# A change to a kernel

A Trainium2 kernel in raw Bass. Each change is traced through the code before it is run; then its result is given, and at the end why.

## The inputs

The reference program's inputs, by name, type and shape:

~~~text
x: float32 [4, 256, 256]
itok_BxS_13_99985: int32 [4, 256]
ctx_2048: float32 [4, 256, 256]
L0_attn_Wq: float32 [256, 256]
L0_attn_Wk: float32 [256, 256]
L0_attn_Wv: float32 [256, 256]
L0_attn_Wo: float32 [256, 256]
L0_attn_Wg1: float32 [256, 16]
L0_attn_Wg2: float32 [16, 256]
L0_attn_norm_weight: float32 [256]
L0_ffn_conv_w: float32 [256, 2]
L0_ffn_Wq: float32 [256, 128]
L0_ffn_Wk: float32 [256, 128]
L0_ffn_Wv: float32 [256, 256]
L0_ffn_Wg: float32 [256, 256]
L0_ffn_router_w: float32 [16, 16, 2]
L0_ffn_Wout: float32 [256, 256]
~~~

## The kernel

This version passes the check below. Parts that the changes do not touch are left out, as marked.

~~~python
from contextlib import ExitStack
import numpy as np
import concourse.bass as bass
from concourse import mybir
ALU = mybir.AluOpType
ACT = mybir.ActivationFunctionType
AX = mybir.AxisListType
F32 = mybir.dt.float32
I32 = mybir.dt.int32
P = 128
B, S, D = 4, 256, 256
TILES = B * S // P
KT = D // P
H, HD = 16, 16
HK = 8
L = B
# ... lines 17 to 20 left out
C_IDENT = 0
# ... lines 22 to 27 left out
C_TRIL = C_ROPE2 + L * 2 * HK
C_POW = C_TRIL + L * L * H
C_SLOT = C_POW + 1
C_END = C_SLOT + P
# ... lines 32 to 38 stand in the diff
    c[:, C_IDENT:C_IDENT + P] = np.eye(P)
    c[:, C_CAUSAL:C_CAUSAL + P] = p[None, :] >= p[:, None]
    slope = 2.0 ** (-8.0 * (np.arange(H) + 1.0) / H)
# ... lines 42 to 60 left out
def decoder_block(nc, x, tokens, ctx, wq, wk, wv, wo, wg1, wg2, norm_w, conv_w, fwq, fwk, fwv, fwg, router, fwout,
                  consts, out):
    stack = ExitStack()
    with stack:
        def sb(name, shape, dt=F32):
            return stack.enter_context(nc.sbuf_tensor(name, shape, dt))
        bank = [stack.enter_context(nc.psum_tensor(f"bank{i}", [P, 512], F32)) for i in range(8)]
        made = {}
        def S_(name):
            if name not in made:
                made[name] = stack.enter_context(nc.semaphore(name))
            return made[name]
        con = sb("con", [P, C_END])
        x_sb = sb("x_sb", [P, TILES, D])
# ... lines 75 to 96 left out
        before = sb("before", [P, 2, E - 1, SLOTS])
# ... lines 98 to 102 left out
        f_out = sb("f_out", [P, KT, D])
# ... lines 104 to 114 left out
        probs = sb("probs", [P, 2, H, P])
# ... lines 116 to 124 left out
        stats = sb("stats", [P, 3, 2, 6])
        agg = sb("agg", [P, 3, TILES, 2])
        rstd = sb("rstd", [P, 3, TILES])
        shift = sb("shift", [P, 3, TILES])
# ... lines 129 to 144 left out
        h2 = h1
        prev = qk[:, 1, :].rearrange("p (c k n) -> p c k n", c=2, k=KT)
        after = qx[:, :, :, :, :].rearrange("p b k h n -> p (b k h n)")
        fq = sb("fq", [P, 2, L, P])
        fv = after.rearrange("p (c l n) -> p c l n", c=2, l=L)
        after2 = probs[:, :, :, :].rearrange("p b h n -> p (b h n)")
        prod = after2[:, 0:1280]
        fpv = after2[:, 1280:3840]
        keys = [xT[:, :, :].rearrange("p k n -> p (k n)"), rope_tab[:, :, :, :].rearrange("p f a n -> p (f a n)")]
        fo = w_qk[:, :, :].rearrange("p k n -> p (k n)")
# ... lines 155 to 174 left out
        conv, uT = after4[:, 0, :, :, :], after4[:, 1, :, :, :]
        fT = onT
        x3 = og
        ident = con[:, C_IDENT:C_IDENT + P]
# ... lines 179 to 188 left out
        def heads(ap, e=HD):
            return ap.rearrange("p (h e) -> p h e", e=e)
        def two(ap):
# ... lines 192 to 197 stand in the diff
            return (l + 1) // 2
        def h2_bank(j):
            return 7 if j >= L and j % 2 else 2
# ... lines 201 to 204 left out
        def pair(l):
            return l * (l + 1) // 2
        block = stack.enter_context(nc.Block())
        @block.sync
        def _(eng):
            eng.dma_start(con[:, :], consts).then_inc(S_("consts_in"), 16)
            for g in range(TILES // 2):
# ... lines 212 to 222 left out
            eng.dma_start(f_out[:, :, :], rows(fwout)).then_inc(S_("f_in"), 16)
# ... lines 224 to 244 left out
            def fetch_second(m):
                eng.wait_ge(S_("y_made"), m + 1)
                for s in range(*ITEMS[m]):
# ... lines 248 to 259 left out
            def store_out(j):
                c, b = j // L, j % L
                eng.wait_ge(S_("out_done"), j + 1)
# ... lines 263 to 275 left out
            eng.wait_ge(S_("stored"), 16 * TILES)
        @block.gpsimd
        def _(eng):
# ... lines 279 to 294 left out
            def sine_part(i):
# ... lines 296 to 300 left out
                dst = rsin[:, i % 2, :].rearrange("p (h s d) -> p h s d", s=2, d=HD // 2)
# ... lines 302 to 324 left out
            def turn_keys(back):
                eng.wait_ge(S_("f_in"), 16 * 7)
                dst = f_w2[:, :, D + H:] if back == 1 else f_w3[:, :, (back - 2) * P:(back - 1) * P]
# ... lines 328 to 364 left out
            def attention_round(i):
                if i + 1 < TILES:
# ... lines 367 to 374 left out
            def route_weights(g):
                c, l0, l1 = GROUPS[g]
# ... lines 377 to 392 left out
                eng.tensor_scalar(same[:, 0:n * l1 * H], same[:, 0:n * l1 * H], 2.0, 0.5, ALU.mult, ALU.add)\
                   .then_inc(S_("same"), 1)
                eng.wait_ge(S_("pick"), 2 * g + 1)
                eng.tensor_scalar(pick[:, 0:n * H], pick[:, 0:n * H], 0.5, float(HK) ** -0.5, ALU.add, ALU.mult)\
# ... lines 397 to 399 left out
            def weigh_values(g):
                c, l0, l1 = GROUPS[g]
                eng.wait_ge(S_("fv_copied"), L * c + l1)
                if c:
                    eng.wait_ge(S_("f_o"), 2)
                for l in range(max(l0, 1), l1):
                    eng.wait_ge(S_("amat"), L * c + l + 1)
                    a, n = pair(l), pool_pairs(l)
                    eng.tensor_tensor(fpv[:, a * D:(a + n) * D].rearrange("p (m e) -> p m e", e=HD),
                                      fv[:, c, 0:n, :].rearrange("p m (h e) -> p (m h) e", e=HD),
                                      amat[:, a * H:(a + n) * H].unsqueeze(2).to_broadcast([P, n * H, HD]), ALU.mult)\
                       .then_inc(S_("f_pv_pool"), 1)
            def gate_values(g):
# ... lines 413 to 424 stand in the diff
                        eng.wait_ge(S_("fT_made"), l + 1)
                    s = slice(l * D, (l + 1) * D)
                    eng.tensor_tensor(heads(fgo[:, s]), heads(fn[:, s]),
                                      frs[:, l * H:(l + 1) * H].unsqueeze(2).to_broadcast([P, H, HD]), ALU.mult)\
                       .then_inc(S_("f_gated"), 1)
            def root_of_last(g):
                c, l0, l1 = GROUPS[g]
                for l in range(l0, l1):
                    ln_scale(2, L * c + l)
# ... lines 434 to 477 left out
            ln_scale(1, 1)
            ln_scale(1, 2)
            ln_scale(1, 3)
# ... lines 481 to 515 stand in the diff
            eng.dma_start(w_qk[:, :, 0:D], rows(wq)).then_inc(S_("wqk_in"), 16)
            eng.dma_start(w_qk[:, :, D:2 * D], rows(wk)).then_inc(S_("wqk_in"), 16)
            eng.wait_ge(S_("wg_zeros"), 2)
# ... lines 519 to 530 left out
            def copy_v(i):
# ... lines 532 to 537 left out
                eng.activation(v_sb[:, i % 3, :, 0:HD], heads(bank[1][:, 0:D]), ACT.Copy).then_inc(S_("v_copied"), 1)
            def expand_q(i):
# ... lines 540 to 543 left out
                for n in range(4):
                    eng.activation(qx[:, i % 2, :, n, :], two(bank[2][:, 0:2 * P]), ACT.Copy,
                                   scale=con[:, C_HEAD + n:C_HEAD + n + 1]).then_inc(S_("q_expanded"), 1)
                if i >= L:
                    eng.activation(qp[:, i % 2, :, :], two(bank[2][:, 0:2 * P]), ACT.Copy).then_inc(S_("q_plain"), 1)
            def copy_kT(i):
# ... lines 550 to 552 left out
                eng.activation(kT[:, i % 3, :, :], two(bank[7][:, 0:D]), ACT.Copy).then_inc(S_("kT_copied"), 1)
            def square_o(i):
                eng.wait_ge(S_("gated"), i + 1)
# ... lines 556 to 558 left out
            def scale1(i):
                eng.wait_ge(S_("ln0_shift"), i + 1)
                eng.activation(h1[:, i, :], x1[:, i % 2, :], ACT.Identity, bias=shift[:, 0, i:i + 1],
                               scale=rstd[:, 0, i:i + 1]).then_inc(S_("h1_done"), 1)
            def scale2(j):
                eng.wait_ge(S_("ln1_shift"), j + 1)
                eng.activation(h2[:, j, :], x2[:, j % 2, :], ACT.Identity, bias=shift[:, 1, j:j + 1],
                               scale=rstd[:, 1, j:j + 1]).then_inc(S_("h2_done"), 1)
# ... lines 567 to 570 left out
            def copy_oT(i):
# ... lines 572 to 574 left out
                eng.activation(oT[:, i % 2, :], bank[5][:, :], ACT.Copy).then_inc(S_("oT_copied"), 1)
            def copy_onT(i):
# ... lines 577 to 579 left out
                eng.activation(onT[:, i % 2, :, :], two(bank[6][:, 0:D]), ACT.Copy).then_inc(S_("onT_copied"), 1)
# ... lines 581 to 607 left out
            def copy_xsT(n):
                s0, s1 = ITEMS[n % len(ITEMS)]
                eng.wait_ge(S_("xsT_made"), n + 1)
                if n >= 2:
                    eng.wait_ge(S_("z_made"), n - 1)
                eng.activation(xsT[:, n % 2, :, 0:s1 - s0, :],
                               bank[7][:, :].rearrange("p (k s n) -> p k s n", k=KT, s=2)[:, :, 0:s1 - s0, :], ACT.Copy)\
                   .then_inc(S_("xsT_copied"), 1)
            def silu_z(n):
                s0, s1 = ITEMS[n % len(ITEMS)]
                eng.wait_ge(S_("z_made"), n + 1)
                if n >= 2:
                    eng.wait_ge(S_("activated"), n - 1)
                else:
                    eng.wait_ge(S_("roped"), TILES)
                eng.activation(zsil[:, n % 2, 0:(s1 - s0) * D], bank[0][:, 0:(s1 - s0) * D], ACT.Silu)\
                   .then_inc(S_("z_silu"), 1)
            def copy_ys(n):
                s0, s1 = ITEMS[n % len(ITEMS)]
                eng.wait_ge(S_("y_made"), n + 1)
                if n >= 2:
                    eng.wait_ge(S_(f"ys_stored{(n - 2) % len(ITEMS)}"), 16 * ((n - 2) // len(ITEMS) + 1))
                if n == 0:
                    eng.wait_ge(S_("qkT_made"), TILES)
                    eng.wait_ge(S_("kT_made"), TILES)
                    eng.wait_ge(S_("state_made"), L)
                eng.activation(ys[:, n % 2, 0:(s1 - s0) * D], bank[y_bank(n)][:, 0:(s1 - s0) * D], ACT.Copy)\
                   .then_inc(S_("ys_copied"), 1)
                eng.wait_ge(S_("ys_copied"), n + 1)
                eng.dma_start(ys_d[n // len(ITEMS)][s0 * P:s1 * P, :].rearrange("(s q) d -> q s d", q=P),
                              ys[:, n % 2, 0:(s1 - s0) * D].rearrange("p (s d) -> p s d", d=D))\
                   .then_inc(S_(f"ys_stored{n % len(ITEMS)}"), 16)
            def keep_prev(j):
                eng.wait_ge(S_("conv"), 2 * (j + 1))
                for k in range(KT):
                    eng.activation(prev[:, j % 2, k, :], bank[h2_bank(j)][:, k * P:(k + 1) * P], ACT.Copy,
                                   scale=cw[:, k, 0:1]).then_inc(S_("prev"), 1)
            def silu_conv(j):
                eng.wait_ge(S_("conv"), 2 * (j + 1))
                if j >= 2:
                    eng.wait_ge(S_("f2_made"), j - 1)
                eng.activation(uT[:, j % 2, :, :], conv[:, j % 2, :, :], ACT.Silu).then_inc(S_("uT"), 1)
            def copy_step(j):
                l, c = j % L, j // L
                eng.wait_ge(S_("f2_made"), j + 1)
                eng.activation(fd[:, c, l, :], bank[5][:, D:D + H], ACT.Copy).then_inc(S_("d_copied"), 1)
                eng.activation(th[:, c, l, :], bank[5][:, D:D + H], ACT.Tanh, scale=0.5).then_inc(S_("tanh"), 1)
                if l < 3:
                    eng.activation(keys[c][:, (4 * l + 1) * P:(4 * l + 2) * P], bank[5][:, D + H:D + H + P], ACT.Copy)\
# ... lines 657 to 660 left out
                eng.activation(keys[c][:, 4 * l * P:(4 * l + 1) * P], bank[6][:, 3 * P:4 * P], ACT.Copy)\
                   .then_inc(S_("fk_copied"), 1)
                eng.activation(fv[:, c, l, :], bank[6][:, P:3 * P], ACT.Copy).then_inc(S_("fv_copied"), 1)
                if l < 2:
                    eng.wait_ge(S_("f3_made"), 2 * c + l + 1)
# ... lines 666 to 680 stand in the diff
                eng.wait_ge(S_("fT_made"), L * c + l1)
                if g:
                    eng.wait_ge(S_("fout_made"), L * c + l0)
                n = l1 - l0
                eng.activation(fT[:, 0:n, :, :].rearrange("p l k n -> p (l k n)"), bank[1][:, 0:n * D], ACT.Copy)\
                   .then_inc(S_("fT_copied"), 1)
            def step_in(j):
                silu_conv(j)
# ... lines 689 to 762 left out
            copy_xsT(0)
            silu_z(0)
            copy_ys(0)
            copy_xsT(1)
            silu_z(1)
            copy_ys(1)
            copy_xsT(2)
            silu_z(2)
            copy_ys(2)
            copy_xsT(3)
            silu_z(3)
# ... lines 774 to 836 stand in the diff
            def copy_xT(t):
                eng.wait_ge(S_("xT_made"), t + 1)
                eng.tensor_copy(xT[:, :, t * P:(t + 1) * P], two(bank[x_bank(t)][:, 0:2 * P])).then_inc(S_("xT_copied"), 1)
            chain = [0]
            def link(ins):
                chain[0] += 1
                ins.then_inc(S_("dve_chain"), 1)
                eng.wait_ge(S_("dve_chain"), chain[0])
            def mark_experts():
# ... lines 846 to 849 left out
                eng.tensor_scalar(onehot[:, :, :, 0], ge[:, :, :, 0], -1.0, 1.0, ALU.mult, ALU.add)\
# ... lines 851 to 854 left out
            def place_tokens():
                eng.wait_ge(S_("ranked"), 1)
                rank = bank[6][:, 0:TILES * E].rearrange("p (b c e) -> p b c e", b=B, c=2)
                total = bank[6][:, TILES * E:TILES * E + 2 * E].rearrange("p (c e) -> p c e", c=2)
                link(eng.tensor_scalar(tiles_of[:, :, :], total, 0.0, None, ALU.is_gt))
                for k in range(1, L):
                    link(eng.scalar_tensor_tensor(out=tiles_of[:, :, :], in0=total, scalar=float(k * P),
                                                  in1=tiles_of[:, :, :], op0=ALU.is_gt, op1=ALU.add))
                link(eng.tensor_scalar(first[:, :, 0:1], tiles_of[:, :, 0:1], 0.0, None, ALU.mult))
                for e in range(1, E):
                    link(eng.tensor_tensor(first[:, :, e:e + 1], first[:, :, e - 1:e], tiles_of[:, :, e - 1:e], ALU.add))
                link(eng.scalar_tensor_tensor(out=ranks[:, :, :, :],
                                              in0=first[:, :, :].unsqueeze(1).to_broadcast([P, B, 2, E]),
                                              scalar=float(P), in1=rank, op0=ALU.mult, op1=ALU.add))
                link(eng.tensor_tensor(ranks[:, :, :, :], ranks[:, :, :, :], onehot[:, :, :, :], ALU.mult))
                link(eng.tensor_reduce(pos_f[:, :, :], ranks[:, :, :, :], AX.X, ALU.add))
                eng.tensor_scalar(pos[:, :, :], pos_f[:, :, :], -1.0, None, ALU.add).then_inc(S_("pos"), 1)
# ... lines 872 to 874 left out
                link(eng.tensor_reduce(slot_f[:, :, :], before[:, :, :, :].rearrange("p c e s -> p c s e"), AX.X, ALU.add))
                eng.tensor_copy(slot_e[:, :, :], slot_f[:, :, :]).then_inc(S_("slots_known"), 1)
            def inverse_root(dst, src, n, scale, eps, done):
                v, a = newton[:, 0, 0:n], newton[:, 1, 0:n]
                link(eng.tensor_scalar(v, src, scale, eps, ALU.mult, ALU.add))
                link(eng.tensor_scalar(dst.bitcast(I32), v.bitcast(I32), -0.5, float(0x5f3759df), ALU.mult, ALU.add))
                for step in range(3):
                    link(eng.scalar_tensor_tensor(out=a, in0=v, scalar=-0.5, in1=dst, op0=ALU.mult, op1=ALU.mult))
                    link(eng.tensor_tensor(a, a, dst, ALU.mult))
                    last = eng.scalar_tensor_tensor(out=dst, in0=a, scalar=1.5, in1=dst, op0=ALU.add, op1=ALU.mult)
                    if step < 2:
                        link(last)
                last.then_inc(S_(done), 1)
# ... lines 888 to 901 left out
            def mask_scores(i, g):
# ... lines 903 to 905 left out
                eng.tensor_tensor(probs[:, i % 2, 4 * g:4 * g + 4, :],
                                  bank[3 + g % 2][:, :].rearrange("p (h n) -> p h n", h=4),
                                  causal.unsqueeze(1).to_broadcast([P, 4, P]), ALU.mult).then_inc(S_("probs"), 1)
# ... lines 909 to 914 left out
            def gate_o(i):
# ... lines 916 to 920 left out
                eng.tensor_tensor(heads(og[:, i % 4, :]), heads(bank[1][:, :], 32)[:, :, 0:HD],
                                  heads(gate[:, i, :]), ALU.mult).then_inc(S_("gated"), 1)
# ... lines 923 to 934 left out
            def ln_stats(n, i, xin):
                eng.wait_ge(S_(f"ln{n}_sum"), i + 1)
                eng.bn_stats(stats[:, n, i % 2, :], xin).then_inc(S_(f"ln{n}_bn"), 1)
                eng.wait_ge(S_(f"ln{n}_bn"), i + 1)
                eng.bn_aggr(agg[:, n, i, :], stats[:, n, i % 2, :]).then_inc(S_(f"ln{n}_stats"), 1)
# ... lines 940 to 954 left out
            def centre_values(k):
                eng.wait_ge(S_("wd"), KT)
                link(eng.tensor_reduce(wv_sum[:, k, :], heads(f_w1[:, k, 128:384]), AX.X, ALU.add))
                eng.scalar_tensor_tensor(out=heads(f_w1[:, k, 128:384]),
                                         in0=wv_sum[:, k, :].unsqueeze(2).to_broadcast([P, H, HD]),
                                         scalar=-1.0 / HD, in1=heads(f_w1[:, k, 128:384]),
                                         op0=ALU.mult, op1=ALU.add).then_inc(S_("wv_centred"), 1)
# ... lines 962 to 985 left out
            def activate(n):
                s0, s1 = ITEMS[n % len(ITEMS)]
                eng.wait_ge(S_("z_silu"), n + 1)
                if n >= 2:
                    eng.wait_ge(S_("y_made"), n - 1)
                m = (s1 - s0) * D
                eng.tensor_tensor(aT[:, n % 2, 0:s1 - s0, :, :].rearrange("p s f n -> p (s f n)"), zsil[:, n % 2, 0:m],
                                  bank[0][:, 0:m], ALU.mult).then_inc(S_("activated"), 1)
            def residual2(j):
                eng.wait_ge(S_(f"y_back{j % L}"), 16 * (j // L + 1))
                if j >= 2:
                    eng.wait_ge(S_("h2_done"), j - 1)
                eng.tensor_tensor(x2[:, j % 2, :], yg[:, j % L, :], h1[:, j, :], ALU.add)\
                   .then_inc(S_("ln1_sum"), 1)
                ln_stats(1, j, x2[:, j % 2, :])
            def conv_step(j):
                l = j % L
                eng.wait_ge(S_("h2T_made"), j + 1)
                if j >= 2:
                    eng.wait_ge(S_("uT"), j - 1)
                for k in range(KT):
                    if l == 0:
                        eng.tensor_scalar(conv[:, j % 2, k, :], bank[h2_bank(j)][:, k * P:(k + 1) * P], cw[:, k, 1:2], None, ALU.mult)\
                           .then_inc(S_("conv"), 1)
                    else:
                        eng.wait_ge(S_("prev"), prev_of(j - 1) + k + 1)
                        eng.scalar_tensor_tensor(out=conv[:, j % 2, k, :], in0=bank[h2_bank(j)][:, k * P:(k + 1) * P],
                                                 scalar=cw[:, k, 1:2], in1=prev[:, (j - 1) % 2, k, :],
                                                 op0=ALU.mult, op1=ALU.add).then_inc(S_("conv"), 1)
            def pair_dots(g):
                c, l0, l1 = GROUPS[g]
                eng.wait_ge(S_("fq_copied"), L * c + l1)
                eng.wait_ge(S_("fk_copied"), keys_of(L * c + l1))
                for l in range(l0, l1):
                    a, b = pair(l), pair(l + 1)
                    turned = keys[c][:, l * P:l * P + (l + 1) * 3 * P].rearrange("p (m n) -> p m n", n=3 * P)
                    ins = eng.tensor_tensor(prod[:, a * P:b * P].rearrange("p (m n) -> p m n", n=P),
                                            turned[:, :, 0:P],
                                            fq[:, c, l, :].unsqueeze(1).to_broadcast([P, l + 1, P]), ALU.mult)
                ins.then_inc(S_("f_prod"), 1)
                a, b = pair(l0), pair(l1)
                eng.wait_ge(S_("f_prod"), g + 1)
                eng.tensor_reduce(dots[:, a * H:b * H], heads(prod[:, a * P:b * P], HK), AX.X, ALU.add)\
                   .then_inc(S_("f_dots"), 1)
            def pair_weights(g):
                c, l0, l1 = GROUPS[g]
# ... lines 1032 to 1035 left out
                link(eng.tensor_reduce(cnt[:, 0:n * H].rearrange("p (l h) -> p l h", l=n),
                                       sm.rearrange("p l m h -> p l h m"), AX.X, ALU.add))
# ... lines 1038 to 1042 left out
            def weigh_pairs(g):
                c, l0, l1 = GROUPS[g]
                n = l1 - l0
                wg = wgt[:, 0:n * l1 * H].rearrange("p (l m h) -> p l m h", l=n, m=l1)
                eng.wait_ge(S_("weights"), g + 1)
                eng.wait_ge(S_("f_dots"), g + 1)
                for l in range(l0, l1):
                    a, b = pair(l), pair(l + 1)
                    eng.tensor_tensor(amat[:, a * H:b * H].rearrange("p (m h) -> p m h", h=H),
                                      dots[:, a * H:b * H].rearrange("p (m h) -> p m h", h=H),
                                      wg[:, l - l0, 0:l + 1, :], ALU.mult).then_inc(S_("amat"), 1)
# ... lines 1054 to 1059 stand in the diff
                        if c:
                            eng.wait_ge(S_("f_sq"), 2)
                            eng.wait_ge(S_("f_weighted"), L)
                        a, n, m = 0, 1, 0
                        dst = fo[:, 0:D]
                    else:
                        m = pool_pairs(l)
                        a, n = pair(l) + m, l + 1 - m
                        dst = fpv[:, a * D:(a + n) * D]
                    eng.tensor_tensor(dst.rearrange("p (m e) -> p m e", e=HD),
# ... lines 1070 to 1087 stand in the diff
                eng.tensor_reduce(fvar[:, l0 * H:l1 * H], heads(fsq[:, l0 * D:l1 * D]), AX.X, ALU.add)\
                   .then_inc(S_("f_var"), 1)
            def head_rstd(g0, g1):
                c, l0, l1 = GROUPS[g0][0], GROUPS[g0][1], GROUPS[g1][2]
                s = slice(l0 * H, l1 * H)
                eng.wait_ge(S_("f_var"), g1 + 1)
# ... lines 1094 to 1110 stand in the diff
            copy_xT(3)
            mark_experts()
            copy_xT(4)
# ... lines 1114 to 1198 left out
            residual1(6)
            residual1(7)
            activate(0)
# ... lines 1202 to 1266 stand in the diff
                for k in range(KT):
                    last = eng.transpose(dst[:, k * P:(k + 1) * P], src[:, k * P:(k + 1) * P], ident)
                return last
            def project(dst, lhsT, w):
                for k in range(KT):
                    last = eng.matmul(dst, lhsT[:, k, :], w[:, k, :], start=(k == 0), stop=(k == KT - 1))
                return last
# ... lines 1274 to 1280 left out
            def proj_qk(i):
# ... lines 1282 to 1286 left out
                project(bank[0][:, :], xT[:, :, i * P:(i + 1) * P], w_qk[:, :, :]).then_inc(S_("qk_made"), 1)
            def proj_v(i):
# ... lines 1289 to 1292 left out
                if i >= 3:
                    eng.wait_ge(S_("gated"), i - 2)
                eng.wait_ge(S_("xT_copied"), max(i, 1) + 1)
                project(bank[1][:, 0:D], xT[:, :, i * P:(i + 1) * P], w_v[:, :, :]).then_inc(S_("v_made"), 1)
            def gate_low(c):
# ... lines 1298 to 1301 left out
                for b in range(L):
                    t = L * c + b
                    for k in range(KT):
                        last = eng.matmul(bank[3][32 * (b % 2):32 * (b % 2) + 32, c * D + b // 2 * P:c * D + (b // 2 + 1) * P],
                                          w_g1[:, k, :], xT[:, k, t * P:(t + 1) * P],
                                          start=(k == 0), stop=(k == KT - 1))
                last.then_inc(S_("low_made"), 1)
            def proj_gate(c):
# ... lines 1310 to 1313 left out
                for m in range(2):
                    for half in range(2):
                        rows_ = slice(32 * half, 32 * half + 32)
                        last = eng.matmul(bank[4 + half][:, m * D:(m + 1) * D], xg[rows_, c, m, :], w_g2[rows_, :],
                                          start=True, stop=True)
                last.then_inc(S_("gate_made"), 1)
# ... lines 1320 to 1324 left out
            def turn_k(i):
# ... lines 1326 to 1329 left out
                else:
                    eng.wait_ge(S_("xT_copied"), TILES)
                transpose2(bank[7], qkr[:, i % 2, D:2 * D]).then_inc(S_("kT_made"), 1)
            def scores(i, f):
                eng.wait_ge(S_("q_expanded"), 4 * i + 4)
                eng.wait_ge(S_("kT_copied"), i + 1)
                for half in range(2):
                    done = 4 * i + 2 * f + half
                    if done >= 2:
                        eng.wait_ge(S_("probs"), done - 1)
# ... lines 1340 to 1346 left out
            def attend(i, g):
# ... lines 1348 to 1356 left out
                eng.wait_ge(S_("probs"), 4 * i + g + 1)
# ... lines 1358 to 1360 left out
                for n in range(4):
                    h = 4 * g + n
                    last = eng.matmul(bank[5][32 * n:32 * n + 32, g * P:(g + 1) * P], v_sb[:, i % 3, h, :],
                                      probs[:, i % 2, h, :], start=(i < L), stop=True)
                last.then_inc(S_("o_made"), 1)
            def make_state(i):
                eng.wait_ge(S_("kT_copied"), i + 1)
                eng.wait_ge(S_("v_copied"), i + 1)
                for f in range(KT):
                    last = eng.matmul(bank[7][:, f * P:(f + 1) * P], qkr[:, i % 2, D + f * P:D + (f + 1) * P],
                                      v_sb[:, i % 3, 8 * f:8 * f + 8, 0:HD],
                                      start=True, stop=True)
                last.then_inc(S_("state_made"), 1)
            def turn_back(i):
                eng.wait_ge(S_("oT_copied"), i + 1)
                eng.wait_ge(S_("v_copied"), min(i + 3, TILES))
                if i:
                    eng.wait_ge(S_("gated"), i)
                for g in range(4):
                    last = eng.transpose(bank[1][:, g * P:(g + 1) * P], oT[:, i % 2, g * P:(g + 1) * P], ident)
                last.then_inc(S_("o_back"), 1)
            def turn_expert(n):
# ... lines 1383 to 1388 left out
                for k in range(KT):
                    for r in range(KT):
                        last = eng.transpose(bank[3 + n % 2][:, k * D + r * P:k * D + (r + 1) * P],
                                             ctx_sb[:, n, r, k * P:(k + 1) * P], ident)
                last.then_inc(S_("ctxT_made"), 1)
            def rank_tokens():
# ... lines 1395 to 1398 left out
                eng.wait_ge(S_("xT_copied"), TILES)
# ... lines 1400 to 1402 left out
                for b in range(B):
                    last = eng.matmul(bank[6][:, n:n + m], ones[:, :], flat[:, b * m:(b + 1) * m],
                                      start=(b == 0), stop=(b == B - 1))
                last.then_inc(S_("ranked"), 1)
# ... lines 1407 to 1436 left out
            def project_o(i):
# ... lines 1438 to 1440 left out
                project(bank[6][:, D:2 * D], onT[:, i % 2, :, :], w_o[:, :, :]).then_inc(S_("wo_made"), 1)
            def turn_slots(n):
                c, m = n // len(ITEMS), n % len(ITEMS)
                s0, s1 = ITEMS[m]
                eng.wait_ge(S_(f"xs_in{m}"), 16 * (c + 1))
                if n:
                    eng.wait_ge(S_("xsT_copied"), n)
                else:
                    eng.wait_ge(S_("kT_copied"), TILES)
                for q in range(s0, s1):
                    for k in range(KT):
                        a = (2 * k + q - s0) * P
                        last = eng.transpose(bank[7][:, a:a + P], xs[:, q, k * P:(k + 1) * P], ident)
                last.then_inc(S_("xsT_made"), 1)
            def slots_up(n):
# ... lines 1456 to 1460 left out
                elif n:
                    eng.wait_ge(S_("ys_copied"), n)
                else:
                    eng.wait_ge(S_("qk_silu"), TILES)
                for q in range(s0, s1):
                    eng.wait_ge(S_(f"slot_w{q}"), 16 * (c + 1))
                    for f in range(KT):
                        a = (2 * (q - s0) + f) * P
                        for k in range(KT):
                            last = eng.matmul(bank[0][:, a:a + P], slot_w[:, q, k, f * P:(f + 1) * P],
                                              xsT[:, n % 2, k, q - s0, :], start=(k == 0), stop=(k == KT - 1))
                last.then_inc(S_("z_made"), 1)
            def slots_down(n):
                m = n % len(ITEMS)
                s0, s1 = ITEMS[m]
                eng.wait_ge(S_("activated"), n + 1)
                if n > len(ITEMS):
                    eng.wait_ge(S_("ys_copied"), n)
                elif n == len(ITEMS):
                    eng.wait_ge(S_("probs"), 4 * TILES)
                for q in range(s0, s1):
                    for f in range(KT):
                        last = eng.matmul(bank[y_bank(n)][:, (q - s0) * D:(q - s0 + 1) * D], aT[:, n % 2, q - s0, f, :],
                                          slot_w[:, q, f, :], start=(f == 0), stop=(f == KT - 1))
                last.then_inc(S_("y_made"), 1)
            def transpose_h2(j):
                eng.wait_ge(S_("h2_done"), j + 1)
                if j == 0:
                    eng.wait_ge(S_("q_expanded"), 4 * TILES)
                elif j <= L:
                    eng.wait_ge(S_("conv"), 2 * j)
                    eng.wait_ge(S_("prev"), prev_of(j))
                    eng.wait_ge(S_("fk_copied"), keys_of(j))
                else:
                    eng.wait_ge(S_("conv"), 2 * (j - 1))
                    eng.wait_ge(S_("prev"), prev_of(j - 1))
                    if j == L + 1:
                        eng.wait_ge(S_("xsT_copied"), 2 * len(ITEMS))
                transpose2(bank[h2_bank(j)], h2[:, j, :]).then_inc(S_("h2T_made"), 1)
            def project_step(j):
# ... lines 1501 to 1504 left out
                else:
                    eng.wait_ge(S_("turned"), 4 * KT * 3)
                    eng.wait_ge(S_("wd"), 2)
                    eng.wait_ge(S_("oT_copied"), TILES)
                n = D + H + (P if l < 3 else 0)
                project(bank[5][:, 0:n], uT[:, j % 2, :, :], f_w2[:, :, 0:n]).then_inc(S_("f2_made"), 1)
                if j:
                    eng.wait_ge(S_("fv_copied"), j)
                else:
                    eng.wait_ge(S_("wv_centred"), 2)
                    eng.wait_ge(S_("ln0_sum"), TILES)
                project(bank[6][:, :], uT[:, j % 2, :, :], f_w1[:, :, :]).then_inc(S_("f1_made"), 1)
                if l < 2:
# ... lines 1518 to 1520 left out
                    elif j == L:
                        eng.wait_ge(S_("activated"), 2 * len(ITEMS))
                    else:
                        eng.wait_ge(S_("fk_copied"), keys_of(j))
                    project(bank[2 * (1 - j // L)][:, 0:(2 - l) * P], uT[:, j % 2, :, :], f_w3[:, :, 0:(2 - l) * P])\
                        .then_inc(S_("f3_made"), 1)
            def transpose_f(g):
                c, l0, l1 = GROUPS[g]
                eng.wait_ge(S_("f_gated"), L * c + l1)
                if g:
                    eng.wait_ge(S_("fT_copied"), g)
                else:
                    eng.wait_ge(S_("gated"), TILES)
# ... lines 1534 to 1547 stand in the diff
            transpose_x(2)
            transpose_x(3)
            proj_qk(0)
# ... lines 1551 to 1669 left out
            turn_slots(0)
            slots_up(0)
            slots_down(0)
            turn_slots(1)
            slots_up(1)
            slots_down(1)
            turn_slots(2)
            slots_up(2)
            slots_down(2)
            turn_slots(3)
            slots_up(3)
# ... lines 1681 to 1718 stand in the diff
            project_out(4)
_INS = ["x", "itok_BxS_13_99985", "ctx_2048", "L0_attn_Wq", "L0_attn_Wk", "L0_attn_Wv", "L0_attn_Wo", "L0_attn_Wg1",
        "L0_attn_Wg2", "L0_attn_norm_weight", "L0_ffn_conv_w", "L0_ffn_Wq", "L0_ffn_Wk", "L0_ffn_Wv", "L0_ffn_Wg",
# ... lines 1722 to 1740 left out
~~~

## The check

Each version is built for the chip and then run in the instruction-level simulator with its race detector on. The run must end, and the outputs must be finite and agree with the reference within bounds. A version can fail by a data race, a semaphore race, a deadlock, NaN or inf, wrong values, a read of memory that it has not written, or a refusal by the build. The simulator fills memory that was never written with NaN and refuses most reads of bytes that still belong to an earlier tile.

## Change 1, to the kernel above

~~~diff
--- before.py
+++ after.py
@@ -32,7 +32,7 @@
 SLOTS = 7
 ITEMS = [(0, 2), (2, 4), (4, 6), (6, 7)]
 GROUPS = [(0, 0, 2), (0, 2, 4), (1, 0, 2), (1, 2, 3), (1, 3, 4)]
-LATE = len(GROUPS) - 2
+ROOTS = [1, 1, 2, 3, 3]
 def shape_constants():
     c = np.zeros((P, C_END), np.float32)
     p = np.arange(P)
@@ -192,6 +192,10 @@
             return ap.rearrange("p (k n) -> p k n", k=KT)
         def x_bank(t):
             return t if t < 2 else 6 + t % 2
+        def sum_bank(g):
+            return 1 if g < 2 else 3
+        def out_bank(g):
+            return [4, 4, 4, 7, 2][g]
         def y_bank(n):
             return 3 if n >= len(ITEMS) else 0
         def pool_pairs(l):
@@ -413,12 +417,13 @@
                 c, l0, l1 = GROUPS[g]
                 eng.wait_ge(S_("fg_silu"), L * c + l1)
                 eng.wait_ge(S_("f_o"), g + 1)
+                eng.wait_ge(S_("f_pv"), L * c + 1)
                 for l in range(l0, l1):
                     eng.tensor_tensor(fn[:, l * D:(l + 1) * D], fo[:, l * D:(l + 1) * D], fg[:, L * c + l, :], ALU.mult)\
                        .then_inc(S_("f_weighted"), 1)
             def scale_values(g):
                 c, l0, l1 = GROUPS[g]
-                eng.wait_ge(S_("f_rstd"), min(g, LATE) + 1)
+                eng.wait_ge(S_("f_rstd"), ROOTS[g])
                 eng.wait_ge(S_("f_weighted"), L * c + l1)
                 for l in range(l0, l1):
                     if c:
@@ -481,35 +486,35 @@
             route_weights(0)
             weigh_values(0)
             gate_values(0)
+            route_weights(1)
+            weigh_values(1)
+            gate_values(1)
+            scale_values(0)
+            root_of_last(0)
+            scale_values(1)
+            root_of_last(1)
             gather(4)
             gather(5)
             gather(6)
             gather(7)
             ln_scale(1, 4)
-            route_weights(1)
-            scale_values(0)
             ln_scale(1, 5)
             ln_scale(1, 6)
-            weigh_values(1)
             ln_scale(1, 7)
-            gate_values(1)
-            root_of_last(0)
             route_weights(2)
-            scale_values(1)
+            weigh_values(2)
+            gate_values(2)
+            scale_values(2)
+            root_of_last(2)
             route_weights(3)
-            weigh_values(2)
+            weigh_values(3)
+            gate_values(3)
             route_weights(4)
-            gate_values(2)
-            weigh_values(3)
             weigh_values(4)
-            scale_values(2)
-            gate_values(3)
             gate_values(4)
-            root_of_last(1)
             scale_values(3)
+            root_of_last(3)
             scale_values(4)
-            root_of_last(2)
-            root_of_last(3)
             root_of_last(4)
         @block.scalar
         def _(eng):
@@ -666,15 +671,27 @@
                     eng.activation(keys[c][:, (4 * l + 2) * P:(4 * l + 4 - l) * P], bank[2 * (1 - c)][:, 0:(2 - l) * P],
                                    ACT.Copy)\
                        .then_inc(S_("fk_copied"), 1)
+            def copy_sums(g):
+                c, l0, l1 = GROUPS[g]
+                eng.wait_ge(S_("f_summed"), g + 1)
+                if c:
+                    eng.wait_ge(S_("f_weighted"), L)
+                l0 = max(l0, 1)
+                eng.activation(fo[:, l0 * D:l1 * D], bank[sum_bank(g)][:, 0:(l1 - l0) * D], ACT.Copy)\
+                   .then_inc(S_("f_o"), 1)
             def square_values(g):
                 c, l0, l1 = GROUPS[g]
                 eng.wait_ge(S_("f_o"), g + 1)
+                eng.wait_ge(S_("f_pv"), L * c + 1)
                 if g:
                     eng.wait_ge(S_("f_var"), g)
                 eng.activation(fsq[:, l0 * D:l1 * D], fo[:, l0 * D:l1 * D], ACT.Square).then_inc(S_("f_sq"), 1)
             def finish(j):
+                g = [0, 0, 1, 1, 2, 2, 3, 4][j]
+                eng.wait_ge(S_("ln2_bn"), L * GROUPS[g][0] + GROUPS[g][2])
                 eng.wait_ge(S_("ln2_shift"), j + 1)
-                eng.activation(y[:, j, :], x3[:, j % 4, :], ACT.Identity, bias=shift[:, 2, j:j + 1],
+                l = j % L - GROUPS[g][1]
+                eng.activation(y[:, j, :], bank[out_bank(g)][:, l * D:(l + 1) * D], ACT.Identity, bias=shift[:, 2, j:j + 1],
                                scale=rstd[:, 2, j:j + 1]).then_inc(S_("out_done"), 1)
             def copy_fT(g):
                 c, l0, l1 = GROUPS[g]
@@ -774,63 +791,68 @@
             copy_ys(3)
             copy_xsT(4)
             silu_z(4)
+            copy_ys(4)
+            copy_xsT(5)
+            silu_z(5)
+            copy_ys(5)
+            copy_xsT(6)
+            silu_z(6)
+            copy_ys(6)
+            copy_xsT(7)
+            silu_z(7)
+            copy_ys(7)
             scale2(0)
-            copy_xsT(5)
             scale2(1)
+            scale2(2)
+            scale2(3)
             silu_conv(0)
-            copy_ys(4)
-            scale2(2)
             keep_prev(0)
-            silu_z(5)
-            copy_xsT(6)
-            scale2(3)
             copy_step(0)
-            copy_ys(5)
             silu_conv(1)
             keep_prev(1)
-            silu_z(6)
-            copy_xsT(7)
             copy_step(1)
-            copy_ys(6)
-            silu_z(7)
             silu_conv(2)
-            copy_ys(7)
             keep_prev(2)
-            square_values(0)
             copy_step(2)
             silu_conv(3)
             copy_step(3)
+            copy_sums(0)
+            square_values(0)
+            copy_sums(1)
+            square_values(1)
+            copy_fT(0)
+            finish(0)
+            finish(1)
+            copy_fT(1)
+            finish(2)
+            finish(3)
             scale2(4)
+            scale2(5)
+            scale2(6)
+            scale2(7)
             silu_conv(4)
             keep_prev(4)
-            copy_fT(0)
-            scale2(5)
-            scale2(6)
             copy_step(4)
-            scale2(7)
-            square_values(1)
             silu_conv(5)
             keep_prev(5)
             copy_step(5)
+            silu_conv(6)
             keep_prev(6)
-            silu_conv(6)
-            finish(0)
+            copy_step(6)
             silu_conv(7)
-            finish(1)
-            copy_step(6)
-            copy_fT(1)
             copy_step(7)
+            copy_sums(2)
             square_values(2)
-            square_values(3)
             copy_fT(2)
-            square_values(4)
-            finish(2)
-            finish(3)
-            copy_fT(3)
-            copy_fT(4)
             finish(4)
             finish(5)
+            copy_sums(3)
+            square_values(3)
+            copy_sums(4)
+            square_values(4)
+            copy_fT(3)
             finish(6)
+            copy_fT(4)
             finish(7)
         @block.vector
         def _(eng):
@@ -1054,6 +1076,8 @@
             def weigh_values(g):
                 c, l0, l1 = GROUPS[g]
                 eng.wait_ge(S_("fv_copied"), L * c + l1)
+                if c:
+                    eng.wait_ge(S_("f_summed"), 2)
                 for l in range(l0, l1):
                     eng.wait_ge(S_("amat"), L * c + l + 1)
                     if l == 0:
@@ -1070,18 +1094,6 @@
                                       fv[:, c, m:m + n, :].rearrange("p m (h e) -> p (m h) e", e=HD),
                                       amat[:, a * H:(a + n) * H].unsqueeze(2).to_broadcast([P, n * H, HD]), ALU.mult)\
                        .then_inc(S_("f_pv"), 1)
-            def sum_values(g):
-                c, l0, l1 = GROUPS[g]
-                for l in range(max(l0, 1), l1):
-                    a, b = pair(l), pair(l + 1)
-                    eng.wait_ge(S_("f_pv"), L * c + l + 1)
-                    eng.wait_ge(S_("f_pv_pool"), 3 * c + l)
-                    if c:
-                        eng.wait_ge(S_("f_sq"), 2)
-                        eng.wait_ge(S_("f_weighted"), L)
-                    ins = eng.tensor_reduce(fo[:, l * D:(l + 1) * D],
-                                            fpv[:, a * D:b * D].rearrange("p (m n) -> p n m", n=D), AX.X, ALU.add)
-                ins.then_inc(S_("f_o"), 1)
             def head_var(g):
                 c, l0, l1 = GROUPS[g]
                 eng.wait_ge(S_("f_sq"), g + 1)
@@ -1094,17 +1106,15 @@
                 if c:
                     eng.wait_ge(S_("f_gated"), L)
                 inverse_root(frs[:, s], fvar[:, s], (l1 - l0) * H, 1.0 / HD, LN_EPS, "f_rstd")
-            def residual3(g):
+            def stats3(g):
                 c, l0, l1 = GROUPS[g]
                 eng.wait_ge(S_("fout_made"), L * c + l1)
                 for l in range(l0, l1):
-                    j = L * c + l
-                    if j >= 4:
-                        eng.wait_ge(S_("out_done"), j - 3)
-                    eng.tensor_tensor(x3[:, j % 4, :], bank[4][:, (l - l0) * D:(l - l0 + 1) * D], h2[:, j, :],
-                                      ALU.add).then_inc(S_("ln2_sum"), 1)
-                for l in range(l0, l1):
-                    ln_stats(2, L * c + l, x3[:, l, :])
+                    i = L * c + l
+                    eng.bn_stats(stats[:, 2, i % 2, :], bank[out_bank(g)][:, (l - l0) * D:(l - l0 + 1) * D])\
+                       .then_inc(S_("ln2_bn"), 1)
+                    eng.wait_ge(S_("ln2_bn"), i + 1)
+                    eng.bn_aggr(agg[:, 2, i, :], stats[:, 2, i % 2, :]).then_inc(S_("ln2_stats"), 1)
             copy_xT(0)
             copy_xT(1)
             copy_xT(2)
@@ -1202,65 +1212,59 @@
             activate(1)
             activate(2)
             activate(3)
+            activate(4)
+            activate(5)
+            activate(6)
+            activate(7)
             residual2(0)
             residual2(1)
-            activate(4)
             residual2(2)
+            residual2(3)
             conv_step(0)
-            residual2(3)
-            activate(5)
             conv_step(1)
-            activate(6)
+            conv_step(2)
+            conv_step(3)
+            pair_dots(0)
             pair_weights(0)
-            pair_dots(0)
-            activate(7)
-            conv_step(2)
             weigh_pairs(0)
             weigh_values(0)
-            sum_values(0)
             head_var(0)
-            head_rstd(0, 0)
-            conv_step(3)
-            residual2(4)
-            residual2(5)
             pair_dots(1)
-            residual2(6)
-            conv_step(4)
             pair_weights(1)
             weigh_pairs(1)
             weigh_values(1)
+            head_var(1)
+            head_rstd(0, 1)
+            stats3(0)
+            stats3(1)
+            residual2(4)
+            residual2(5)
+            residual2(6)
             residual2(7)
-            sum_values(1)
+            conv_step(4)
             conv_step(5)
-            residual3(0)
             conv_step(6)
-            head_var(1)
-            head_rstd(1, 1)
             conv_step(7)
             pair_dots(2)
             pair_weights(2)
             weigh_pairs(2)
             weigh_values(2)
+            head_var(2)
+            head_rstd(2, 2)
+            stats3(2)
             pair_dots(3)
             pair_weights(3)
-            sum_values(2)
+            weigh_pairs(3)
+            weigh_values(3)
+            head_var(3)
             pair_dots(4)
-            weigh_pairs(3)
             pair_weights(4)
-            weigh_values(3)
             weigh_pairs(4)
-            head_var(2)
             weigh_values(4)
-            head_rstd(2, 2)
-            sum_values(3)
-            sum_values(4)
-            head_var(3)
-            residual3(1)
             head_var(4)
             head_rstd(3, 4)
-            residual3(2)
-            residual3(3)
-            residual3(4)
+            stats3(3)
+            stats3(4)
         @block.tensor
         def _(eng):
             def transpose2(dst, src):
@@ -1534,14 +1538,39 @@
                 for l in range(l0, l1):
                     transpose2(bank[1][:, (l - l0) * D:(l - l0 + 1) * D], fgo[:, l * D:(l + 1) * D])\
                         .then_inc(S_("fT_made"), 1)
+            def sum_pairs(g):
+                c, l0, l1 = GROUPS[g]
+                eng.wait_ge(S_("f_pv"), L * c + l1)
+                eng.wait_ge(S_("f_pv_pool"), 3 * c + l1 - 1)
+                if g == 0:
+                    eng.wait_ge(S_("gated"), TILES)
+                elif g == 1:
+                    eng.wait_ge(S_("fT_copied"), 1)
+                elif g == 2:
+                    eng.wait_ge(S_("ys_copied"), 2 * len(ITEMS))
+                else:
+                    eng.wait_ge(S_("f_o"), g)
+                l0 = max(l0, 1)
+                for l in range(l0, l1):
+                    for m in range(l + 1):
+                        a = (pair(l) + m) * D
+                        last = eng.matmul(bank[sum_bank(g)][:, (l - l0) * D:(l - l0 + 1) * D], ident, fpv[:, a:a + D],
+                                          start=(m == 0), stop=(m == l))
+                last.then_inc(S_("f_summed"), 1)
             def project_out(g):
                 c, l0, l1 = GROUPS[g]
                 eng.wait_ge(S_("fT_copied"), g + 1)
-                if g:
-                    eng.wait_ge(S_("ln2_sum"), L * c + l0)
+                if g == 0:
+                    eng.wait_ge(S_("probs"), 4 * TILES)
+                elif g < 3:
+                    eng.wait_ge(S_("out_done"), 2 * g)
+                else:
+                    eng.wait_ge(S_("conv"), 2 * TILES)
                 for l in range(l0, l1):
-                    project(bank[4][:, (l - l0) * D:(l - l0 + 1) * D], fT[:, l - l0, :, :], f_out[:, :, :])\
-                        .then_inc(S_("fout_made"), 1)
+                    dst = bank[out_bank(g)][:, (l - l0) * D:(l - l0 + 1) * D]
+                    for k in range(KT):
+                        eng.matmul(dst, fT[:, l - l0, k, :], f_out[:, k, :], start=(k == 0), stop=False)
+                    eng.matmul(dst, ident, h2[:, L * c + l, :], start=False, stop=True).then_inc(S_("fout_made"), 1)
             transpose_x(0)
             transpose_x(1)
             proj_v(0)
@@ -1681,38 +1710,43 @@
             slots_down(3)
             turn_slots(4)
             slots_up(4)
+            slots_down(4)
             turn_slots(5)
+            slots_up(5)
+            slots_down(5)
+            turn_slots(6)
+            slots_up(6)
+            slots_down(6)
+            turn_slots(7)
+            slots_up(7)
+            slots_down(7)
             transpose_h2(0)
-            slots_down(4)
-            slots_up(5)
-            turn_slots(6)
             project_step(0)
-            slots_down(5)
             transpose_h2(1)
-            slots_up(6)
-            turn_slots(7)
             project_step(1)
-            slots_down(6)
-            slots_up(7)
             transpose_h2(2)
-            slots_down(7)
             project_step(2)
             transpose_h2(3)
             project_step(3)
+            sum_pairs(0)
+            sum_pairs(1)
+            transpose_f(0)
+            project_out(0)
+            transpose_f(1)
+            project_out(1)
             transpose_h2(4)
-            transpose_f(0)
             project_step(4)
             transpose_h2(5)
+            project_step(5)
             transpose_h2(6)
-            project_out(0)
-            project_step(5)
+            project_step(6)
             transpose_h2(7)
-            project_step(6)
-            transpose_f(1)
             project_step(7)
-            project_out(1)
+            sum_pairs(2)
             transpose_f(2)
             project_out(2)
+            sum_pairs(3)
+            sum_pairs(4)
             transpose_f(3)
             project_out(3)
             transpose_f(4)
~~~

### Trace

1. The diff, hunk by hunk.
 - Constants: `LATE` goes, `ROOTS = [1, 1, 2, 3, 3]` comes.
 - Helpers: `sum_bank` (1 for g<2, else 3) and `out_bank` (4, 4, 4, 7, 2).
 - Pool `gate_values` and `scale_values`: a new `f_pv` wait, and the `f_rstd` threshold becomes `ROOTS[g]`.
 - Pool program: group 0/1 work is finished before gathers 4..7.
 - Scalar: new `copy_sums(g)` (PSUM to `fo`, `f_o`); `square_values` gains an `f_pv` wait; `finish` reads `bank[out_bank(g)]` instead of `x3`.
 - Scalar program: reordered into phases.
 - Vector: `weigh_values` gains an `f_summed` wait for c=1; `sum_values` is removed; `residual3` becomes `stats3`, reading PSUM.
 - Vector program: reordered.
 - Tensor: new `sum_pairs(g)` (identity matmuls of `fpv` into bank 1 or 3, `f_summed`); `project_out` adds h2 by an identity matmul and has new waits.
 - Tensor program: reordered.

2. Is `ROOTS` right? `head_rstd(0, 1)`, `(2, 2)` and `(3, 4)` each reach `inverse_root(..., "f_rstd")`, whose `last.then_inc` adds 1. Groups 0 and 1 need 1, group 2 needs 2, groups 3 and 4 need 3. This equals `ROOTS`.

3. Do `f_pv` and `f_pv_pool` reach the values `sum_pairs` asks for? The vector `weigh_values` adds 1 per l, l=0 included. After g=0 `f_pv` is 2, after g=1 it is 4, after g=2 it is 6, then 7 and 8; `L * c + l1` gives 2, 4, 6, 7, 8. Pool adds one for each l≥1: 1, 3, 4, 5, 6; `3 * c + l1 - 1` gives 1, 3, 4, 5, 6. Both close.

4. Does the sum use the right shapes and legal operands? For g=0, l0 becomes 1 and l1 is 2: m=0,1, `a = (1+m)*256`, output bank 1 columns 0:256. For g=1, l=2 uses a=(3..5)*256 and l=3 uses a=(6..9)*256, so fpv ends at 2560, its width. Output is 512 fp32, one bank. `ident` is 128×128 from `con`, moving width 256, fp32 output in PSUM. ScalarE reads PSUM in `copy_sums`, which the Trainium skill's PSUM page allows. The start flags are taken per output range: a second group in the bank clears the bits over the bank, but l=2 has already finished its chain before l=3 starts, so its data stays. Legal.

5. Is bank 1 free between sum groups? Group 0 writes columns 0:256 and group 1 writes 0:512, so group 1 must follow `copy_sums(0)`. The guard printed for it is:
 `elif g == 1: eng.wait_ge(S_("fT_copied"), 1)`.
 `fT_copied` is incremented in `copy_fT`: `.then_inc(S_("fT_copied"), 1)`. The first increment is that of `copy_fT(0)` on the scalar queue. Can it occur before `sum_pairs(1)`?

6. Follow `copy_fT(0)`. It waits `S_("fT_made"), L * c + l1` = 2. `fT_made` is incremented per l in `transpose_f`: `transpose2(bank[1]...).then_inc(S_("fT_made"), 1)`, on the tensor queue. The new tensor program is:
 `sum_pairs(0)`, `sum_pairs(1)`, `transpose_f(0)`, `project_out(0)`, `transpose_f(1)`.
 So `transpose_f(0)` stands behind `sum_pairs(1)` on the same instruction stream, and the wait blocks that stream. The edge is: `sum_pairs(1)` needs `copy_fT(0)`, which needs `transpose_f(0)`, which needs `sum_pairs(1)` to pass. That is a cycle.

7. Could `fT_copied` get its 1 from elsewhere? `transpose_f(g)` waits `S_("fT_copied"), g` and `project_out(g)` waits `g + 1`, which fit one increment per group and none before group 0. If some unseen line had bumped it early, `project_out(0)` in the old code would have passed before its `fT` was written. No printed line outside `copy_fT` increments it.

8. A second cycle check on the scalar stream. The order is `copy_sums(0)`, `square_values(0)`, `copy_sums(1)`, `square_values(1)`, `copy_fT(0)`. `copy_sums(1)` waits `f_summed >= 2`, whose second increment is the end of `sum_pairs(1)`. So even the scalar stream alone puts `copy_fT(0)` behind `sum_pairs(1)`. A third path: `transpose_f(0)` waits `f_gated >= 2` from `scale_values(0)`, which waits `f_rstd >= 1`, hence `head_rstd(0, 1)`, hence `f_var >= 2`, hence `square_values(1)`, hence `f_o >= 2`. All three paths need `sum_pairs(1)` first.

9. Does the run reach that point? Tensor: slots 4..7, then `transpose_h2(0)` and steps 0..3. `slots_down(4)` waits `activated >= 5`; vector now runs `activate(4)` before `residual2(0)`, and scalar runs `silu_z(4)` before `copy_ys(4)`, so it proceeds. `conv_step(1)` needs `prev`, given by `keep_prev(0)` on scalar after `silu_conv(0)`, consistent. `pair_dots(0)` needs `fq_copied` and `fk_copied` of steps 0 and 1, which do not depend on sums. `sum_pairs(0)` waits `f_pv >= 2`, `f_pv_pool >= 1` and `gated >= TILES`; all come from earlier work. `copy_sums(0)` then gives `f_o` = 1, and pool `gate_values(0)` passes with `f_pv >= 1`. Pool then does `route_weights(1)` and `weigh_values(1)`, giving `f_pv_pool` = 3, and stops at `scale_values(0)`. Tensor stops at the `fT_copied` wait. Some waits inside `project_step` and `route_weights` are left out; nothing printed stops the run earlier.

10. Remaining places, briefly. Is `fo[:, 0:D]` ordered for `square_values(0)`? It is written by the vector at l=0 and the new `f_pv` wait of 1 covers it. `finish` derives g by list and waits `ln2_bn` to 2, 4, 6, 7, 8, so both readers of one out bank are kept apart. `project_out(1)` waits `out_done >= 2` before rewriting bank 4, and `project_out(2)` waits 4, each equal to the prior finishes. `project_out(3)` and `(4)` use banks 7 and 2 behind `conv >= 16`; bank 7's h2 for j=7 is read by the convolution, and `keep_prev(7)` is not called. `sum_pairs(2)` uses bank 3 after `ys_copied >= 8`, the last reader of y_bank 3. These close.

11. Is any data race certain before the stall? Early writes to `prod` and `fpv` alias `probs`, whose last reader is the attention matmul; step 0's `oT_copied >= TILES` wait in `project_step` precedes `fq`/`fk`, so `pair_dots(0)` is behind it. The earlier phases only separate work that was interleaved. No race was found ahead of the stall.

12. Ranking. The wait of `sum_pairs(1)` on `fT_copied >= 1` sits ahead of the only instruction that can lead to it, on every schedule, by three separate paths. The tensor, scalar, vector and pool streams then wait for ever. The forecast is a deadlock.

Verdict before the run: it deadlocks (chance of passing: 2 in 100).

### Result

The version deadlocked.

~~~text
DeadlockException: Deadlock detected!
simulate(): machine quiescent with 46 timeline(s) still parked — deadlock:
  core 0 I-1192: parked on SemWait { wait: SyncWait { sync_type: semaphore, id: 219, ant_name: Some("f_summed"), wait_mode: sem_ge_imm, wait_value: Some(2), wait_reg: None }, receive_overhead_ns: 8 }
  core 0 I-1879: parked on SemWait { wait: SyncWait { sync_type: semaphore, id: 220, ant_name: Some("f_sq"), wait_mode: sem_ge_imm, wait_value: Some(2), wait_reg: None }, receive_overhead_ns: 7 }
[cut]
~~~

## Trying a fix

Step 6 of the trace found this cycle. The printed parks fit it: `f_summed` at 2 is the wait of `copy_sums(1)`, and `f_sq` at 2 that of `head_var(1)`, both behind `sum_pairs(1)`. The rest of the message is cut.

~~~diff
--- before.py
+++ after.py
@@ -1546,5 +1546,5 @@
                     eng.wait_ge(S_("gated"), TILES)
                 elif g == 1:
-                    eng.wait_ge(S_("fT_copied"), 1)
+                    eng.wait_ge(S_("f_o"), 1)
                 elif g == 2:
                     eng.wait_ge(S_("ys_copied"), 2 * len(ITEMS))
~~~

`sum_pairs(1)` has to wait only until `copy_sums(0)` has read bank 1, which `f_o` at 1 states; that copy needs only `sum_pairs(0)`. `transpose_f(0)` then overwrites bank 1 behind `f_gated`, which follows `copy_sums(1)` through `f_sq`, `f_var` and `f_rstd`. The printed waits of the later groups close. The remaining risk is a second fault that the stall hid, such as an alias of `y` or a wait in left-out lines. Chance of passing: 83 in 100.

The patched version passed the check.

The pass confirms for the simulator, though the patched version was not run on a chip, that the forecast's risks, a hidden wait or an alias of `y`, did not show. The patch cures the fault: group 1 waits for the read that frees bank 1 and adds no further order. It gives up no part of the change, and no other printed wait needed mending for the check. No hunk was tested alone.

## Why change 1 failed

A wait that guards the reuse of a bank must not pass before the last reader ahead of the reuse is done, and what raises it must not depend on an instruction behind the wait in the same stream. For `sum_pairs(1)` that reader is `copy_sums(0)`. Before the change `sum_values` reduced `fpv` straight into `fo`, so no sum used bank 1; on that bank `fT_copied` kept only the transposes of the groups apart.

The rule comes from the code's order. The Trainium skill's page on debugging hangs names an unsatisfiable set of semaphore waits as a cause of a hang, so a chip would hang too (not run).

The trace in hindsight. The forecast was right. Step 6 decided it, and step 8 holds too: the order of the scalar stream closes the cycle even without `transpose_f(0)`.

Step 9 is false where it says Pool "stops at `scale_values(0)`". The Pool order is `weigh_values(1)`, `gate_values(1)`, `scale_values(0)`, and `gate_values(1)` waits for `f_o` at `g + 1`, which is 2, while `copy_sums(0)` gives 1. Pool therefore goes no further than `gate_values(1)`.

Steps 9 and 11 rest partly on left-out lines. The parked waits settle that the run gets as far as `copy_sums(1)`; the patched version settles step 10's bank checks for the simulator.

To carry over. When a wait is added to one engine's stream, or calls are moved around a wait, find the increments that can satisfy it and check that enough of them to reach its count do not depend on an instruction placed later in that same stream.
